# A change to a kernel

A Trainium2 kernel in Tile for eight cores. Each change is traced through the code before it is run; then its result is given, and at the end why.

## The inputs

From the reference program:

~~~python
kernel_name = 'mk_seq_preln_d1_jaxref_r8_11cc29'
~~~

The reference program's inputs, by name, type and shape, before any split over the cores:

~~~text
L0_attn_x: bfloat16 [4, 256, 512]
L0_attn_in_proj_w: bfloat16 [18560, 512]
L0_attn_conv_w: bfloat16 [10240, 1, 4]
L0_attn_conv_b: bfloat16 [10240]
L0_attn_dt_bias: bfloat16 [128]
L0_attn_A_log: bfloat16 [128]
L0_attn_D: bfloat16 [128]
L0_attn_norm_w: bfloat16 [8192]
L0_attn_out_proj_w: bfloat16 [512, 8192]
L0_ffn_w1: bfloat16 [1792, 512]
L0_ffn_w1_scale: bfloat16 [14, 4]
L0_ffn_w3: bfloat16 [1792, 512]
L0_ffn_w3_scale: bfloat16 [14, 4]
L0_ffn_w2: bfloat16 [512, 1792]
L0_ffn_w2_scale: bfloat16 [4, 14]
~~~

## The kernel

This version passes the check below.

~~~python
import numpy as np
import ml_dtypes
import concourse.bass as bass
import concourse.tile as tile
from concourse import mybir
BF = mybir.dt.bfloat16
F32 = mybir.dt.float32
ACT = mybir.ActivationFunctionType
ALU = mybir.AluOpType
ENG = mybir.EngineType
GROUPS = [list(range(8))]
def input_shard_spec():
    ab = ("core_a", "core_b")
    abh = ("core_a", "core_b", "hbm")
    return {
        "L0_attn_dt_bias": (abh,),
        "L0_attn_A_log": (abh,),
        "L0_attn_D": (abh,),
        "L0_attn_norm_w": (abh,),
        "L0_attn_out_proj_w": (None, abh),
        "L0_ffn_w1": ("hbm", ab),
        "L0_ffn_w1_scale": ("hbm", ab),
        "L0_ffn_w3": ("hbm", ab),
        "L0_ffn_w3_scale": ("hbm", ab),
        "L0_ffn_w2": (ab, "hbm"),
        "L0_ffn_w2_scale": (ab, "hbm"),
    }
def kernel(tc, ins, outs):
    from contextlib import ExitStack
    nc = tc.nc
    V, S, PE, G, SY = nc.vector, nc.scalar, nc.tensor, nc.gpsimd, nc.sync
    x = ins["L0_attn_x"].rearrange("b (z p) d -> p (b z) d", p=128)
    w_in = ins["L0_attn_in_proj_w"]
    out = outs[0]
    es = ExitStack()
    with es:
        cst = es.enter_context(tc.tile_pool(name="cst", bufs=1))
        wk = es.enter_context(tc.tile_pool(name="wk", bufs=2))
        dr = es.enter_context(tc.tile_pool(name="dr", bufs=1, space=bass.MemoryType.DRAM))
        ps = es.enter_context(tc.tile_pool(name="ps", bufs=1, space=bass.MemoryType.PSUM))
        es.enter_context(tc.manual_schedule(engines={ENG.Activation, ENG.PE, ENG.DVE, ENG.Pool}))
        cnt = {}
        def mm(shape, dt, name):
            return ps.tile(shape, dt, name=name, tag="mm", bufs=5)
        pid = nc.partition_id()
        idn = np.zeros((128, 192), dtype=np.float32)
        idn[:, 0:128] = np.eye(128)
        idn[0:64, 128:192] = np.eye(64)
        idn[64:128, 128:192] = np.eye(64)
        ident_d = nc.inline_tensor(idn.astype(ml_dtypes.bfloat16), name="ident_c")
        cm = np.zeros((128, 576), dtype=np.float32)
        cm[:, 0:128] = np.triu(np.ones((128, 128)))
        cm[0, 128:192] = 1
        cm[1, 192:256] = 1
        for r in range(8):
            for p in range(16):
                for t in range(4):
                    cm[16 * r + p, 256 + 64 * t + 16 * t + p] = 1
                for t in range(2):
                    cm[16 * r + p, 512 + 32 * t + 16 * t + p] = 1
        cm_d = nc.inline_tensor(cm.astype(ml_dtypes.bfloat16), name="cm_c")
        idf_d = nc.inline_tensor(np.eye(16, dtype=np.float32), name="idf_c")
        xa = cst.tile([128, 8, 512], BF, name="xa")
        SY.dma_start(out=xa[:, 0:2, :], in_=x[:, 0:2, :])
        idt = cst.tile([128, 192], BF, name="idt")
        G.dma_start(out=idt[:], in_=ident_d[:, :])
        ident, ident2 = idt[:, 0:128], idt[:, 128:192]
        wn = cst.tile([128, 18, 512], BF, name="wn")
        S.dma_start(out=wn[:, 0:2, :], in_=w_in[16384:18432].rearrange("(n g p) d -> g p n d", n=2, g=8)[bass.ds(pid, 1)].rearrange("g p n d -> (g p) n d"))
        wn_dt = cst.tile([16, 512], BF, name="wn_dt")
        S.dma_start(out=wn_dt[:], in_=w_in[bass.ds(pid * 16 + 18432, 16), :])
        SY.dma_start(out=xa[:, 2:4, :], in_=x[:, 2:4, :])
        cwr = cst.tile([64, 128, 4], BF, name="cwr")
        cwd = ins["L0_attn_conv_w"].rearrange("(n p) o k -> n p (o k)", p=128)
        cwh = ins["L0_attn_conv_w"].rearrange("(j a p) o k -> j a p (o k)", a=2, p=128)
        for a in range(2):
            S.dma_start(out=cwr[32 * a : 32 * a + 1], in_=cwd[bass.ds(pid + (64 + 8 * a), 1), :, :])
            S.dma_start(out=cwr[32 * a + 1 : 32 * a + 5], in_=cwh[bass.ds(pid * 4, 4), a])
        rows = cst.tile([20, 128], BF, name="rows")
        V.memset(rows[:], 0.0)
        cb = ins["L0_attn_conv_b"]
        G.dma_start(out=rows[8:10, :], in_=cb[8192:10240].rearrange("(a g q) -> g a q", a=2, g=8)[bass.ds(pid, 1)].rearrange("g a q -> (g a) q"))
        G.dma_start(out=rows[10:18, :], in_=cb.rearrange("(n p) -> n p", p=128)[bass.ds(pid * 8, 8), :])
        for i, nm in enumerate(("dt_bias", "A_log")):
            G.dma_start(out=rows[18 + i : 19 + i, 0:16], in_=ins[f"L0_attn_{nm}"].rearrange("(o h) -> o h", o=1))
        G.dma_start(out=rows[0:8, :], in_=ins["L0_attn_norm_w"].rearrange("(n p) -> n p", p=128))
        def ld_w(t0, n, base):
            SY.dma_start(out=wn[:, t0 : t0 + n, :], in_=w_in[bass.ds(pid * 1024 + base, 128 * n), :].rearrange("(n p) d -> p n d", p=128))
        ld_w(2, 2, 8192)
        ld_w(4, 2, 8192 + 256)
        ld_w(6, 2, 8192 + 512)
        ld_w(8, 2, 8192 + 768)
        ld_w(10, 4, 0)
        ld_w(14, 4, 512)
        cmt = cst.tile([128, 576], BF, name="cmt")
        SY.dma_start(out=cmt[:], in_=cm_d[:, :])
        SY.dma_start(out=xa[:, 4:8, :], in_=x[:, 4:8, :])
        d28 = cst.tile([2, 8], BF, name="d28")
        SY.dma_start(out=d28[:], in_=ins["L0_attn_D"].rearrange("(c h) -> h c", h=2))
        idf = cst.tile([16, 16], F32, name="idf")
        SY.dma_start(out=idf[:], in_=idf_d[:, :])
        nhalf = cst.tile([128, 1], F32, name="nhalf")
        G.memset(nhalf[:], -0.5)
        zer = cst.tile([128, 256], BF, name="zer")
        V.memset(zer[:], 1.0)
        ones = cst.tile([128, 1], BF, name="ones")
        G.memset(ones[:], 1.0)
        hps = [cst.tile([128, 2, 260], BF, name=f"hp{i}") for i in range(5)]
        for t in hps:
            G.memset(t[:, :, 0:4], 0.0)
        wdtT = cst.tile([128, 4, 16], BF, name="wdtT")
        def rsqrt_eps(dst, src, mul):
            n, p = dst.shape[1], dst.shape[0]
            tmp = wk.tile([128, 8], F32, name="rs_tmp", bufs=3)
            V.tensor_scalar(out=tmp[0:p, 0:n], in0=src, scalar1=mul, scalar2=1e-5, op0=ALU.mult, op1=ALU.add)
            G.tensor_tensor(out=dst, in0=tmp[0:p, 0:n], in1=nhalf[0:p, 0:1].to_broadcast([p, n]), op=ALU.pow)
        xnT, lnst = {}, {}
        def stat_z(b, z):
            if z == 0:
                lnst[b] = (wk.tile([128, 2, 2], F32, name="mv"), wk.tile([128, 2], F32, name="ln_rs"))
            mv, rs = lnst[b]
            st = wk.tile([128, 6], F32, name="bn_st")
            V.bn_stats(out=st[:], in_=xa[:, 2 * b + z, :])
            V.bn_aggr(out=mv[:, z, :], in_=st[:])
            if z == 1:
                rsqrt_eps(rs[:], mv[:, :, 1], 1.0)
        def ln_stat(b):
            stat_z(b, 0)
            stat_z(b, 1)
        xns = {}
        def ln_n(b):
            mv, rs = lnst[b]
            xns[b] = []
            for z in range(2):
                xn = wk.tile([128, 512], BF, name="xn")
                V.tensor_scalar(out=xn[:], in0=xa[:, 2 * b + z, :], scalar1=mv[:, z, 0:1], scalar2=rs[:, z : z + 1], op0=ALU.subtract, op1=ALU.mult)
                xns[b].append(xn)
        def ln_t(b):
            xT = wk.tile([128, 4, 256], BF, name="xT", bufs=3)
            pt = mm([128, 4, 256], BF, "ptx")
            for z in range(2):
                for k in range(4):
                    PE.transpose(pt[:, k, 128 * z : 128 * z + 128], xns[b][z][:, 128 * k : 128 * k + 128], ident)
            if b % 2:
                S.copy(out=xT[:], in_=pt[:])
            else:
                V.tensor_copy(out=xT[:], in_=pt[:])
            xnT[b] = xT
        WT = cst.tile([128, 4, 2304], BF, name="WT")
        def wtrans(e2, eng):
            pt = mm([128, 4, 256], BF, "ptw")
            for k in range(4):
                for e in range(2):
                    if e2 < 5:
                        o_ = pt[:, k, :].rearrange("p (e a q) -> p a e q", e=2, a=2)[:, e]
                    else:
                        o_ = pt[:, k, 128 * e : 128 * e + 128]
                    PE.transpose(o_, wn[:, 2 * e2 + e, 128 * k : 128 * k + 128], ident)
            if eng is S:
                S.copy(out=WT[:, :, 256 * e2 : 256 * e2 + 256], in_=pt[:])
            else:
                V.tensor_copy(out=WT[:, :, 256 * e2 : 256 * e2 + 256], in_=pt[:])
        warm = mm([128, 256], F32, "warm")
        for i in range(30):
            PE.matmul(warm[:], lhsT=zer[:, 0:128], rhs=zer[:], start=True, stop=True)
        stat_z(0, 0)
        stat_z(0, 1)
        stat_z(1, 0)
        ln_n(0)
        stat_z(1, 1)
        ln_t(0)
        wtrans(0, S)
        ptd = mm([128, 4, 16], BF, "ptd")
        for k in range(4):
            PE.transpose(ptd[:, k, :], wn_dt[:, 128 * k : 128 * k + 128], idt[0:16, 0:16])
        V.tensor_copy(out=wdtT[:], in_=ptd[:])
        wtrans(1, V)
        ptr = mm([128, 68], BF, "ptr")
        for k in range(4):
            for a in range(2):
                for e in range(2):
                    c0 = 20 + 12 * k + 6 * e
                    PE.transpose(ptr[64 * a : 64 * a + 64, c0 : c0 + 5], cwr[32 * a : 32 * a + 5, 64 * e : 64 * e + 64, k], idt[32 * a : 32 * a + 5, 32 * a : 32 * a + 5])
        PE.transpose(ptr[:, 0:20], rows[:], idt[0:20, 0:20])
        par = cst.tile([128, 68], F32, name="par")
        V.tensor_copy(out=par[:, 0:20], in_=ptr[:, 0:20])
        V.tensor_copy(out=par[:, 20:68].rearrange("p (n j) -> p n j", j=6)[:, :, 0:5], in_=ptr[:, 20:68].rearrange("p (n j) -> p n j", j=6)[:, :, 0:5])
        dgw = cst.tile([128, 10, 4, 64], BF, name="dgw")
        def mk_dgw(c):
            V.tensor_tensor(out=dgw[:, c], in0=ident2.unsqueeze(1).to_broadcast([128, 4, 64]),
                            in1=par[:, 20 + 6 * (c % 2) + c // 2 : 68 : 12].unsqueeze(2).to_broadcast([128, 4, 64]), op=ALU.mult)
        Acol = cst.tile([16, 1], F32, name="Acol")
        S.activation(Acol[:], par[0:16, 19:20], ACT.Exp)
        V.tensor_scalar(out=Acol[:], in0=Acol[:], scalar1=-1.0, scalar2=None, op0=ALU.mult)
        tri = cmt[:, 0:128]
        dtts, asums, Acs, ads, ALs = {}, {}, {}, {}, {}
        def dt_mm(b):
            pd = mm([16, 256], F32, "pd")
            for k in range(4):
                PE.matmul(pd[:], lhsT=wdtT[:, k, :], rhs=xnT[b][:, k, :], start=(k == 0), stop=(k == 3))
            dt_ = wk.tile([16, 256], F32, name="dt_", bufs=2)
            S.activation(dt_[:], pd[:], ACT.Softplus, bias=par[0:16, 18:19])
            Acs[b] = dt_
        def dt_a(b):
            dt_ = Acs[b]
            V.tensor_scalar(out=dt_[:], in0=dt_[:], scalar1=0.0, scalar2=100.0, op0=ALU.max, op1=ALU.min)
            dtb = wk.tile([16, 256], BF, name="dtb", bufs=2)
            V.tensor_copy(out=dtb[:], in_=dt_[:])
            V.tensor_scalar(out=dt_[:], in0=dt_[:], scalar1=Acol[:, 0:1], scalar2=None, op0=ALU.mult)
            Ac = wk.tile([16, 256], F32, name="Ac", bufs=2)
            V.tensor_tensor_scan(out=Ac[:], data0=zer[0:16, :], data1=dt_[:], initial=0.0, op0=ALU.mult, op1=ALU.add)
            ad = dr.tile([16, 256], F32, name=f"ad{b}")
            SY.dma_start(out=ad[:], in_=Ac[:])
            ads[b] = ad
            Acs[b] = (dtb, Ac)
        def dt_b(b):
            dtb, Ac = Acs[b]
            pdt = mm([128, 2, 16], BF, "pdt")
            pas = mm([128, 2, 16], F32, "pas")
            for tb in range(2):
                PE.transpose(pdt[:, tb, :], dtb[:, 128 * tb : 128 * tb + 128], idt[0:16, 0:16])
            for tb in range(2):
                PE.transpose(pas[:, tb, :], Ac[:, 128 * tb : 128 * tb + 128], idf[:])
            dtt = wk.tile([128, 2, 16], BF, name="dtt")
            V.tensor_copy(out=dtt[:], in_=pdt[:])
            dtts[b] = dtt
            asum = wk.tile([128, 2, 16], F32, name="asum")
            V.tensor_copy(out=asum[:], in_=pas[:])
            asums[b] = asum
        def al_dma(b):
            ALs[b] = []
            for q in range(2):
                al = cst.tile([128, 8, 256], F32, name=f"AL{q}_{b}", tag=f"AL{q}")
                SY.dma_start(out=al[:], in_=ads[b][8 * q : 8 * q + 8, :].partition_broadcast(128))
                ALs[b].append(al)
        hsTs, sgs, xchs = {}, {}, {}
        hpb = {}
        def proj(b, c0):
            pp = mm([128, 2, 256], F32, "pp")
            for i in range(2):
                c = c0 + i
                for k in range(4):
                    PE.matmul(pp[:, i, :], lhsT=WT[:, k, 128 * c : 128 * c + 128], rhs=xnT[b][:, k, :], start=(k == 0 and i == 0), stop=(k == 3), skip_group_check=True)
            return pp
        def a_proj(b, j):
            pp = proj(b, 2 * j)
            hp = hps[cnt.setdefault("hp", 0) % 5]
            cnt["hp"] += 1
            hpb[j] = hp
            if j % 2 == 0 if b == 0 else j % 4 == 1:
                V.tensor_copy(out=hp[:, :, 4:260], in_=pp[:])
            else:
                S.copy(out=hp[:, :, 4:260], in_=pp[:])
        def a_conv(b, js):
            hsT = hsTs[b]
            pcs = [ps.tile([128, 2, 256], F32, name=f"pc{a}", tag=f"pc{a}", bufs=1) for a in range(2)]
            for i, j in enumerate(js):
                for k in range(4):
                    for e in range(2):
                        for a in range(2):
                            PE.matmul(pcs[a][64 * e : 64 * e + 64, i, :], lhsT=dgw[64 * a : 64 * a + 64, 2 * j + e, k, :],
                                      rhs=hpb[j][64 * a : 64 * a + 64, e, 1 + k : 257 + k], start=(k == 0 and i == 0), stop=(k == 3), skip_group_check=True)
            for i, j in enumerate(js):
                for a in range(2):
                    c = 2 * j + a
                    S.activation(hsT[:, c, :], pcs[a][:, i, :], ACT.Silu, bias=par[:, 8 + c : 9 + c])
        def g_tile(b, j):
            pp = proj(b, 10 + 2 * j)
            S.activation(sgs[b][:, 2 * j : 2 * j + 2, :], pp[:], ACT.Silu)
        def xch_half(b, z):
            if z == 0:
                xchs[b] = wk.tile([128, 2, 16, 64], BF, name="xch", bufs=2)
            xch = xchs[b]
            pt = mm([128, 16, 64], BF, "ptx2")
            ptf = pt[:].rearrange("p h d -> p (h d)")
            for c in range(8):
                PE.transpose(ptf[:, 128 * c : 128 * c + 128], hsTs[b][:, 2 + c, 128 * z : 128 * z + 128], ident)
            V.tensor_tensor(out=xch[:, z], in0=pt[:], in1=dtts[b][:, z, :].unsqueeze(2).to_broadcast([128, 16, 64]), op=ALU.mult)
        def a_thunks(b):
            hsTs[b] = wk.tile([128, 10, 256], BF, name="hsT")
            sgs[b] = wk.tile([128, 8, 256], BF, name="sg")
            d = {f"P{j}": (lambda j=j: a_proj(b, j)) for j in range(5)}
            d.update(C01=lambda: a_conv(b, (0, 1)), C23=lambda: a_conv(b, (2, 3)), C4=lambda: a_conv(b, (4,)))
            d.update({f"G{j}": (lambda j=j: g_tile(b, j)) for j in range(4)})
            d.update({f"X{z}": (lambda z=z: xch_half(b, z)) for z in range(2)})
            return d
        def go(d, names):
            for n_ in names.split():
                d[n_]()
        A = {0: a_thunks(0)}
        a0 = A[0]
        mk_dgw(0)
        mk_dgw(1)
        dt_mm(0)
        go(a0, "P0")
        wtrans(2, S)
        mk_dgw(2)
        mk_dgw(3)
        go(a0, "P1")
        dt_a(0)
        ln_n(1)
        wtrans(3, V)
        dt_b(0)
        al_dma(0)
        ln_t(1)
        dt_mm(1)
        go(a0, "P2")
        go(a0, "C01")
        wtrans(4, S)
        mk_dgw(4)
        mk_dgw(5)
        go(a0, "P3")
        wtrans(5, V)
        mk_dgw(6)
        mk_dgw(7)
        go(a0, "P4")
        dt_a(1)
        go(a0, "C23")
        wtrans(6, S)
        mk_dgw(8)
        mk_dgw(9)
        go(a0, "G0")
        wtrans(7, V)
        go(a0, "G1 C4")
        wtrans(8, S)
        dt_b(1)
        go(a0, "G2 G3")
        won = cst.tile([128, 4, 1024], BF, name="won")
        SY.dma_start(out=won[:], in_=ins["L0_attn_out_proj_w"].rearrange("(n p) i -> p n i", p=128))
        w1a = cst.tile([128, 4, 128], BF, name="w1a")
        w1b = cst.tile([128, 3, 128], BF, name="w1b")
        w3n = cst.tile([128, 7, 128], BF, name="w3n")
        w2n = cst.tile([128, 7, 128], BF, name="w2n")
        w1v = ins["L0_ffn_w1"].rearrange("(n p) d -> p n d", p=128)
        SY.dma_start(out=w1a[:], in_=w1v[:, 0:4, :])
        SY.dma_start(out=w1b[:], in_=w1v[:, 4:7, :])
        SY.dma_start(out=w3n[:], in_=ins["L0_ffn_w3"].rearrange("(n p) d -> p n d", p=128))
        SY.dma_start(out=w2n[:], in_=ins["L0_ffn_w2"].rearrange("o (n f) -> o n f", n=7))
        scl = cst.tile([128, 3, 7], BF, name="scl")
        for i, nm in enumerate(("w1", "w3", "w2")):
            SY.dma_start(out=scl[:, i, :], in_=ins[f"L0_ffn_{nm}_scale"].rearrange("a b -> (a b)").partition_broadcast(128))
        NT, T0 = (4, 2, 2), (0, 4, 6)
        xo = [cst.tile([16 * NT[h], 512], BF, name=f"xo{h}") for h in range(3)]
        xr = ins["L0_attn_x"].rearrange("b (z r p) d -> (b z) r p d", z=2, r=8)
        for t in range(8):
            h, u = (0, t) if t < 4 else (t // 2 - 1, t % 2)
            SY.dma_start(out=xo[h][16 * u : 16 * u + 16, :], in_=xr[t, bass.ds(pid, 1), :, :].rearrange("r p d -> (r p) d"))
        pdc = mm([128, 8], F32, "pdc")
        PE.matmul(pdc[:], lhsT=cmt[0:2, 128:256], rhs=d28[:], start=True, stop=True)
        dcol = cst.tile([128, 8], F32, name="dcol")
        V.tensor_copy(out=dcol[:], in_=pdc[:])
        dgD = cst.tile([128, 8, 128], BF, name="dgD")
        WoT = cst.tile([128, 8, 512], BF, name="WoT")
        F3 = cst.tile([128, 8, 896], BF, name="F3")
        F2X = cst.tile([128, 7168], BF, name="F2X", tag="wn")
        F2 = F2X[:, 0:7168].rearrange("p (r f) -> p r f", r=8)
        fl = lambda t: t[:].rearrange("p j f -> p (j f)")
        def prep_wo(c):
            pt = mm([128, 512], BF, "pto")
            for o in range(4):
                PE.transpose(pt[:, 128 * o : 128 * o + 128], won[:, o, 128 * c : 128 * c + 128], ident)
            if c >= 6:
                S.activation(WoT[:, c, :], pt[:], ACT.Copy, scale=par[:, c : c + 1])
            else:
                V.tensor_scalar(out=WoT[:, c, :], in0=pt[:], scalar1=par[:, c : c + 1], scalar2=None, op0=ALU.mult)
            G.tensor_scalar(out=dgD[:, c, :], in0=ident, scalar1=dcol[:, c : c + 1], scalar2=None, op0=ALU.mult)
        def prep_t(i):
            pt = mm([128, 7, 128], BF, "ptf")
            srcs = ((w1a, 0, 4), (w1b, 4, 7)) if i == 0 else (((w3n, w2n)[i - 1], 0, 7),)
            for t, j0, j1 in srcs:
                for j in range(j0, j1):
                    PE.transpose(pt[:, j, :], t[:, j - j0, :], ident)
            for t, j0, j1 in srcs:
                V.tensor_tensor(out=t[:], in0=pt[:, j0:j1, :], in1=scl[:, i, j0:j1].unsqueeze(2).to_broadcast([128, j1 - j0, 128]), op=ALU.mult)
        F1 = []
        def gather(*pairs):
            with tc.collective(replica_groups=GROUPS, shared_outs=[p[0] for p in pairs], sems=1) as cc:
                (recv,) = cc.sems
                n = sum(cc.remote_dma_broadcast_einops(d_, fl(t), remote_sem=recv, repeat="R p f -> S p R f") for d_, t in pairs)
                cc.wait_inc(recv, n, acquire=[p[0] for p in pairs])
        def prep_f32():
            gather((F3[:], w3n), (F2, w2n))
        def prep_f1():
            F1.append(cst.tile([128, 8, 512], BF, name="F1a", tag="xa"))
            F1.append(cst.tile([128, 8, 384], BF, name="F1b", tag="won"))
            gather((F1[0][:], w1a), (F1[1][:], w1b))
        M0s, M1s = {}, {}
        def e_thunks(b):
            hsT = hsTs[b]
            d = {}
            cb0 = wk.tile([128, 256], BF, name="cb0")
            cb1 = wk.tile([128, 128], BF, name="cb1")
            M0 = [wk.tile([128, 8, 256], BF, name="M0", bufs=2) for _ in range(2)]
            M1 = [wk.tile([128, 8, 128], BF, name="M1", bufs=2) for _ in range(2)]
            M0s[b], M1s[b] = M0, M1
            asum = asums[b]
            Ds = {}
            def cb():
                pcb = mm([128, 384], F32, "pcb")
                PE.matmul(pcb[:, 0:256], lhsT=hsT[:, 0, 0:128], rhs=hsT[:, 1, :], start=True, stop=True, skip_group_check=True)
                PE.matmul(pcb[:, 256:384], lhsT=hsT[:, 0, 128:256], rhs=hsT[:, 1, 128:256], start=False, stop=True, skip_group_check=True)
                V.tensor_tensor(out=cb0[:, 0:128], in0=pcb[:, 0:128], in1=tri, op=ALU.mult)
                V.tensor_copy(out=cb0[:, 128:256], in_=pcb[:, 128:256])
                V.tensor_tensor(out=cb1[:], in0=pcb[:, 256:384], in1=tri, op=ALU.mult)
            def sub(u):
                if u > 5:
                    return
                q, i = divmod(u, 3)
                l0, sb = (0 if i == 0 else 128), (1 if i == 2 else 0)
                D = wk.tile([128, 8, 128], F32, name="Dt", bufs=4)
                Ds[u] = D
                G.tensor_tensor(out=D[:], in0=ALs[b][q][:, :, l0 : l0 + 128],
                                in1=asum[:, sb, 8 * q : 8 * q + 8].unsqueeze(2).to_broadcast([128, 8, 128]), op=ALU.subtract)
            def mul(o_, c_, w):
                V.tensor_tensor(out=o_, in0=o_, in1=c_.unsqueeze(1).to_broadcast([128, 8, w]), op=ALU.mult)
            def clamp(u):
                V.tensor_scalar(out=Ds[u][:], in0=Ds[u][:], scalar1=0.0, scalar2=None, op0=ALU.min)
            def e_(u):
                q, i = divmod(u, 3)
                o_ = (M0[q][:, :, 0:128], M0[q][:, :, 128:256], M1[q][:])[i]
                S.activation(o_, Ds[u][:], ACT.Exp)
                sub(u + 4)
                if i == 0 and q == 1:
                    mul(M1[0][:], cb1[:], 128)
                if i == 1:
                    clamp(u + 1)
                if i == 2:
                    if q == 0:
                        clamp(3)
                    mul(M0[q][:], cb0[:], 256)
                    if q == 1:
                        mul(M1[1][:], cb1[:], 128)
            d["CB"] = cb
            d.update({f"D{u}": (lambda u=u: sub(u)) for u in range(4)})
            d["D"] = lambda: clamp(0)
            d.update({f"E{u}": (lambda u=u: e_(u)) for u in range(6)})
            return d
        yrs = {}
        def y_thunks(b):
            hsT, sg, xch = hsTs[b], sgs[b], xchs[b]
            M0, M1 = M0s[b], M1s[b]
            g = sg
            pss = ps.tile([128, 2], F32, name="pss", tag="pss", bufs=1)
            def ss_mm(cp, g2):
                for i in range(2):
                    c = 2 * cp + i
                    for tb in range(2):
                        PE.matmul(pss[:, tb : tb + 1], lhsT=g2[:, i, 128 * tb : 128 * tb + 128], rhs=ones[:], start=(c == 0 and tb == 0), stop=(c == 7), skip_group_check=True)
            g2s = {}
            def y_(cp):
                py = ps.tile([128, 2, 256], F32, name="py", tag=f"pc{cp % 2}", bufs=1)
                for i in range(2):
                    c = 2 * cp + i
                    for hh in range(2):
                        PE.matmul(py[64 * hh : 64 * hh + 64, i, :], lhsT=dgD[:, c, 64 * hh : 64 * hh + 64], rhs=hsT[:, 2 + c, :], start=(i == 0), stop=False, skip_group_check=True)
                for i in range(2):
                    c = 2 * cp + i
                    for hh in range(2):
                        h = 2 * c + hh
                        PE.matmul(py[64 * hh : 64 * hh + 64, i, :], lhsT=xch[:, 0, h, :], rhs=M0[h // 8][:, h % 8, :], start=False, stop=False, skip_group_check=True)
                    for hh in range(2):
                        h = 2 * c + hh
                        PE.matmul(py[64 * hh : 64 * hh + 64, i, 128:256], lhsT=xch[:, 1, h, :], rhs=M1[h // 8][:, h % 8, :], start=False, stop=(i == 1), skip_group_check=True)
                gc = g[:, 2 * cp : 2 * cp + 2, :]
                V.tensor_tensor(out=gc, in0=py[:], in1=sg[:, 2 * cp : 2 * cp + 2, :], op=ALU.mult)
                g2 = wk.tile([128, 2, 256], BF, name="g2", bufs=2)
                V.tensor_tensor(out=g2[:], in0=gc, in1=gc, op=ALU.mult)
                g2s[cp] = g2
            ysend = wk.tile([128, 2, 512], BF, name="ysend", bufs=1)
            rstd = wk.tile([128, 2], F32, name="rstd")
            def s_(cp):
                ss_mm(cp, g2s[cp])
                if cp == 3:
                    rsqrt_eps(rstd[:], pss[:], 1.0 / 1024.0)
            def o_(tb):
                po = mm([128, 512], F32, "po")
                for c in range(8):
                    PE.matmul(po[:], lhsT=g[:, c, 128 * tb : 128 * tb + 128], rhs=WoT[:, c, :], start=(c == 0), stop=(c == 7))
                V.tensor_scalar(out=ysend[:, tb, :], in0=po[:], scalar1=rstd[:, tb : tb + 1], scalar2=None, op0=ALU.mult)
            def send():
                yrt = cst.tile([128, 2, 512], BF, name=f"yr{b}")
                yr = yrt[:]
                with tc.collective(replica_groups=GROUPS, shared_outs=[yr], sems=1) as cc:
                    (recv,) = cc.sems
                    inc = cc.remote_dma_broadcast_einops(
                        yr.rearrange("q z f -> q (z f)").rearrange_multi_partition("(R p) f -> R p f", R=8),
                        ysend[:].rearrange("q z f -> q (z f)").rearrange_multi_partition("(S p) f -> S p f", S=8),
                        remote_sem=recv, rearrange="R S p f -> S R p f")
                    cc.wait_inc(recv, inc, acquire=[yr])
                yrs[b] = yr
            d = {f"Y{i}": (lambda i=i: y_(i)) for i in range(4)}
            d.update({f"S{i}": (lambda i=i: s_(i)) for i in range(4)})
            d.update({f"O{i}": (lambda i=i: o_(i)) for i in range(2)})
            d["SEND"] = send
            return d
        osl = out.rearrange("b (z r p) d -> (b z) p r d", z=2, r=8)
        def ffn_gen(part):
            nt = NT[part]
            T = 16 * nt
            px = mm([T, 512], F32, "px")
            PE.matmul(px[:], lhsT=idt[0:T, 0:T], rhs=xo[part][:], start=True, stop=False)
            for u in range(nt):
                t = T0[part] + u
                c0 = 256 + 64 * u if part == 0 else 512 + 32 * u
                PE.matmul(px[:], lhsT=cmt[:, c0 : c0 + T], rhs=yrs[t // 2][:, t % 2, :], start=False, stop=(u == nt - 1))
            st = wk.tile([128, 6], F32, name="bn_st")
            V.bn_stats(out=st[0:T], in_=px[:])
            mv = wk.tile([128, 2], F32, name="mv2")
            V.bn_aggr(out=mv[0:T], in_=st[0:T])
            rs = wk.tile([128, 2], F32, name="ln_rs")
            rsqrt_eps(rs[0:T, 0:1], mv[0:T, 1:2], 1.0)
            x2 = wk.tile([128, 512], F32, name="x2", bufs=2)
            V.tensor_copy(out=x2[0:T], in_=px[:])
            yield
            xn = wk.tile([128, 512], BF, name="xn")
            V.tensor_scalar(out=xn[0:T], in0=x2[0:T], scalar1=mv[0:T, 0:1], scalar2=rs[0:T, 0:1], op0=ALU.subtract, op1=ALU.mult)
            yield
            ptx = mm([128, 4, T], BF, "ptx")
            for k in range(4):
                PE.transpose(ptx[:, k, :], xn[0:T, 128 * k : 128 * k + 128], idt[0:T, 0:T])
            x2T = wk.tile([128, 4, T], BF, name=f"x2T{part}", bufs=1)
            V.tensor_copy(out=x2T[:], in_=ptx[:])
            yield
            hT = wk.tile([128, 14, T], BF, name=f"hT{part}", tag=f"hT{part % 2}", bufs=1)
            for (a0, a1) in ((0, 7), (7, 14)):
                n = a1 - a0
                pg = mm([128, n, T], F32, "pg")
                pu = mm([128, n, T], F32, "pu")
                for p_ in (pg, pu):
                    for j in range(n):
                        for k in range(4):
                            if p_ is pu:
                                lw = F3[:, 2 * k + a0 // 7, 128 * j : 128 * j + 128]
                            elif j < 4:
                                lw = F1[0][:, 2 * k + a0 // 7, 128 * j : 128 * j + 128]
                            else:
                                lw = F1[1][:, 2 * k + a0 // 7, 128 * (j - 4) : 128 * (j - 4) + 128]
                            PE.matmul(p_[:, j, :], lhsT=lw, rhs=x2T[:, k, :], start=(j == 0 and k == 0), stop=(k == 3), skip_group_check=True)
                sgl = wk.tile([128, 512], BF, name="sgl")
                sv = sgl[:, 0 : n * T].rearrange("p (n t) -> p n t", n=n)
                S.activation(sv, pg[:], ACT.Silu)
                V.tensor_tensor(out=hT[:, a0:a1, :], in0=pu[:], in1=sv, op=ALU.mult)
                yield
            om = cst.tile([T, 512], BF, name=f"om{part}", tag=("wn_dt", "cwr")[part % 2])
            pf = mm([128, 4, T], F32, "pf")
            for o in range(4):
                for fb in range(14):
                    PE.matmul(pf[:, o, :], lhsT=F2[:, 2 * o + fb // 7, 128 * (fb % 7) : 128 * (fb % 7) + 128], rhs=hT[:, fb, :], start=(o == 0 and fb == 0), stop=(fb == 13), skip_group_check=True)
            yT = wk.tile([128, 4, T], BF, name=f"yT{part}", bufs=1)
            V.tensor_copy(out=yT[:], in_=pf[:])
            yield
            pfo = mm([T, 512], F32, "pfo")
            for o in range(4):
                PE.matmul(pfo[:, 128 * o : 128 * o + 128], lhsT=yT[:, o, :], rhs=ident, start=(o == 0), stop=True, skip_group_check=True)
            V.tensor_tensor(out=om[:], in0=pfo[:], in1=x2[0:T], op=ALU.add)
            oall = cst.tile([T, 8, 512], BF, name=f"oall{part}", tag=("WT", "AL0", "AL1")[part])
            with tc.collective(replica_groups=GROUPS, shared_outs=[oall[:]], sems=1) as cc:
                (recv,) = cc.sems
                inc = cc.remote_dma_broadcast_einops(oall[:], om[:], remote_sem=recv, repeat="R p f -> S p R f")
                cc.wait_inc(recv, inc, acquire=[oall[:]])
            for u in range(nt):
                SY.dma_start(out=osl[T0[part] + u], in_=oall[16 * u : 16 * u + 16, :, :])
            yield
        def seq(names, *ds):
            for n_ in names.split():
                for d in ds:
                    if n_ in d:
                        d[n_]()
                        break
                else:
                    raise KeyError(n_)
        wo = {f"W{c}": (lambda c=c: prep_wo(c)) for c in range(8)}
        wo.update({f"F{i}": (lambda i=i: prep_t(i)) for i in range(3)})
        E = {}
        A[1] = a_thunks(1)
        E[0] = e_thunks(0)
        misc = {"L2": lambda: ln_stat(2), "L3": lambda: ln_stat(3), "N2": lambda: ln_n(2), "N3": lambda: ln_n(3), "T2": lambda: ln_t(2), "T3": lambda: ln_t(3)}
        seq("D0 D1 D2 L2 D3 D CB P0 X0 E0 P1 X1 N2 E1 P2 W0 W1 E2 P3 W2 T2 E3 W3 W4 E4 P4 L3 W5 E5", misc, {k_: a0[k_] for k_ in ("X0", "X1")}, E[0], A[1], wo)
        al_dma(1)
        E[1] = e_thunks(1)
        seq("C01 W6 G0 W7 N3 C23 D0 G1 D1 F1 T3 G2 D2 C4 D3 F2 G3 X0 X1", A[1], E[1], wo, misc)
        prep_f32()
        dt_mm(2)
        dt_mm(3)
        ffn = [ffn_gen(p) for p in range(3)]
        def nx(p, n=1):
            for _ in range(n):
                next(ffn[p], None)
        for b in range(1, 4):
            last = b == 3
            if not last:
                A[b + 1] = a_thunks(b + 1)
            Yb = y_thunks(b - 1)
            Z = {"P0": lambda: nx(0, 1), "P1": lambda: nx(0, 1), "P2": lambda: None, "P3": lambda: None, "P4": lambda: None} if last else A[b + 1]
            dts = {"A2": lambda: dt_a(2) if b == 1 else None, "A3": lambda: dt_a(3) if b == 1 else None}
            seq("CB D Y0 E0 P0 Y1 E1 P1 Y2 S0 A2 E2 P2 Y3 S1 E3 P3 S2 A3 E4 P4 S3 O0 E5 O1 SEND", Z, E[b], Yb, dts)
            if b == 1:
                dt_b(2)
            if not last:
                al_dma(b + 1)
                E[b + 1] = e_thunks(b + 1)
            if b == 1:
                seq("C01 G0 C23 D0 G1 D1", A[2], E[2])
                dt_b(3)
                seq("C4 D2 F0 G2 D3 G3 X0 X1", A[2], wo, E[2])
                prep_f1()
            if b == 2:
                seq("C01 D0 D1", A[3], E[3])
                nx(0)
                seq("G0 C23 D2 D3", A[3], E[3])
                nx(0)
                seq("G1", A[3])
                nx(0)
                seq("C4 G2", A[3])
                nx(0)
                seq("G3 X0", A[3], E[3])
                nx(0)
                seq("X1", A[3], E[3])
        Y3 = y_thunks(3)
        go(Y3, "Y0 Y1 Y2 S0 Y3 S1 S2")
        nx(1)
        go(Y3, "S3 O0")
        nx(1)
        go(Y3, "O1 SEND")
        nx(1, 2)
        nx(2)
        nx(1, 2)
        nx(2, 3)
        nx(1, 2)
        nx(2, 9)
~~~

## The check

Each version is built for the chip and then run in the instruction-level simulator with its race detector on. The run must end, and the outputs must be finite and agree with the reference within bounds. A version can fail by a data race, a semaphore race, a deadlock, NaN or inf, wrong values, a read of memory that it has not written, or a refusal by the build. The simulator fills memory that was never written with NaN and refuses most reads of bytes that still belong to an earlier tile. Tile gives a tile its slot at its first write; tiles of one tag take their slots in the order in which the code first writes them, while other ready work may be reordered; a deadlock over slots is found when the kernel is built.

## Change 1, to the kernel above

~~~diff
--- before.py
+++ after.py
@@ -247,7 +247,7 @@
             hp = hps[cnt.setdefault("hp", 0) % 5]
             cnt["hp"] += 1
             hpb[j] = hp
-            if j % 2 == 0 if b == 0 else j % 4 == 1:
+            if b == 0 and j % 2 == 0:
                 V.tensor_copy(out=hp[:, :, 4:260], in_=pp[:])
             else:
                 S.copy(out=hp[:, :, 4:260], in_=pp[:])
@@ -420,19 +420,12 @@
                 o_ = (M0[q][:, :, 0:128], M0[q][:, :, 128:256], M1[q][:])[i]
                 S.activation(o_, Ds[u][:], ACT.Exp)
                 sub(u + 4)
-                if i == 0 and q == 1:
-                    mul(M1[0][:], cb1[:], 128)
-                if i == 1:
-                    clamp(u + 1)
-                if i == 2:
-                    if q == 0:
-                        clamp(3)
-                    mul(M0[q][:], cb0[:], 256)
-                    if q == 1:
-                        mul(M1[1][:], cb1[:], 128)
             d["CB"] = cb
             d.update({f"D{u}": (lambda u=u: sub(u)) for u in range(4)})
-            d["D"] = lambda: clamp(0)
+            d.update({f"K{u}": (lambda u=u: clamp(u)) for u in (0, 2, 3, 5)})
+            for q in range(2):
+                d[f"M0{q}"] = lambda q=q: mul(M0[q][:], cb0[:], 256)
+                d[f"M1{q}"] = lambda q=q: mul(M1[q][:], cb1[:], 128)
             d.update({f"E{u}": (lambda u=u: e_(u)) for u in range(6)})
             return d
         yrs = {}
@@ -575,10 +568,12 @@
         A[1] = a_thunks(1)
         E[0] = e_thunks(0)
         misc = {"L2": lambda: ln_stat(2), "L3": lambda: ln_stat(3), "N2": lambda: ln_n(2), "N3": lambda: ln_n(3), "T2": lambda: ln_t(2), "T3": lambda: ln_t(3)}
-        seq("D0 D1 D2 L2 D3 D CB P0 X0 E0 P1 X1 N2 E1 P2 W0 W1 E2 P3 W2 T2 E3 W3 W4 E4 P4 L3 W5 E5", misc, {k_: a0[k_] for k_ in ("X0", "X1")}, E[0], A[1], wo)
+        seq("D0 D1 D2 L2 D3 CB P0 K0 X0 E0 P1 X1 N2 E1 K2 P2 W0 W1 E2 P3 K3 M00 T2 W2 E3 W3 K5 P4 W4 E4 L3 M10 W5 E5", misc, {k_: a0[k_] for k_ in ("X0", "X1")}, E[0], A[1], wo)
         al_dma(1)
         E[1] = e_thunks(1)
-        seq("C01 W6 G0 W7 N3 C23 D0 G1 D1 F1 T3 G2 D2 C4 D3 F2 G3 X0 X1", A[1], E[1], wo, misc)
+        seq("C01 W6 G0 N3 CB W7 C23 D0 G1 D1 T3 D2", A[1], E[1], wo, misc)
+        seq("M01 M11", E[0])
+        seq("K0 G2 F1 C4 D3 F2 G3 X0 K2 X1 K3", A[1], E[1], wo, misc)
         prep_f32()
         dt_mm(2)
         dt_mm(3)
@@ -592,30 +587,32 @@
                 A[b + 1] = a_thunks(b + 1)
             Yb = y_thunks(b - 1)
             Z = {"P0": lambda: nx(0, 1), "P1": lambda: nx(0, 1), "P2": lambda: None, "P3": lambda: None, "P4": lambda: None} if last else A[b + 1]
-            dts = {"A2": lambda: dt_a(2) if b == 1 else None, "A3": lambda: dt_a(3) if b == 1 else None}
-            seq("CB D Y0 E0 P0 Y1 E1 P1 Y2 S0 A2 E2 P2 Y3 S1 E3 P3 S2 A3 E4 P4 S3 O0 E5 O1 SEND", Z, E[b], Yb, dts)
+            dts = {"A2": lambda: dt_a(2) if b == 1 else None, "AL": lambda: None if last else al_dma(b + 1)}
+            seq("Y0 E0 P0 Y1 A2 E1 P1 AL Y2 S0 E2 P2 M00 Y3 S1 E3 P3 K5 M10 E4 P4 S2 O0 S3 E5 O1 SEND", Z, E[b], Yb, dts)
             if b == 1:
+                dt_a(3)
                 dt_b(2)
-            if not last:
-                al_dma(b + 1)
-                E[b + 1] = e_thunks(b + 1)
+            if last:
+                break
+            E[b + 1] = e_thunks(b + 1)
+            go(A[b + 1], "C01")
+            go(E[b], "M01 M11")
             if b == 1:
-                seq("C01 G0 C23 D0 G1 D1", A[2], E[2])
                 dt_b(3)
-                seq("C4 D2 F0 G2 D3 G3 X0 X1", A[2], wo, E[2])
+                seq("D0 D1 G0 CB C23 D2 D3 K0 F0 G1 C4 G2 K2 G3 X0 K3 X1", A[2], E[2], wo)
                 prep_f1()
             if b == 2:
-                seq("C01 D0 D1", A[3], E[3])
                 nx(0)
-                seq("G0 C23 D2 D3", A[3], E[3])
+                seq("D0 D1 G0 CB C23 D2 D3 K0", A[3], E[3])
                 nx(0)
                 seq("G1", A[3])
                 nx(0)
-                seq("C4 G2", A[3])
+                seq("C4 G2 K2", A[3], E[3])
                 nx(0)
                 seq("G3 X0", A[3], E[3])
                 nx(0)
-                seq("X1", A[3], E[3])
+                seq("K3 X1", A[3], E[3])
+        go(E[3], "M01 M11")
         Y3 = y_thunks(3)
         go(Y3, "Y0 Y1 Y2 S0 Y3 S1 S2")
         nx(1)
~~~

### Trace

1. Diff by hunk.
 - `a_proj`: for b ≥ 1, the P1 copy moves from VectorE to ScalarE. It touches `hp` and an `mm` bank.
 - `e_`/`e_thunks`: inline `clamp` and `mul` calls leave `e_`. New keys K0, K2, K3, K5, M00, M01, M10, M11 replace them, and key `D` goes. Tiles: `Dt` (4 slots), `M0`, `M1`, `cb0`, `cb1` (2 each).
 - Pre-loop `seq` strings are reordered. CB, K0, K2, K3 for batch 1 move ahead of the loop, and M01 M11 of batch 0 come after D2 of batch 1.
 - Loop: CB and D leave the front, `AL` enters after P1, `dt_a(3)` moves behind SEND, and the tail becomes `P4 S2 O0 S3 E5 O1 SEND`. M01/M11 follow C01.
 - `go(E[3], "M01 M11")` is added before Y3.

2. `a_proj` copy. Can ScalarE holding P1 create a slot cycle? In the loop, ScalarE runs E0, P0 copy, E1, P1 copy, E2, P2 copy, E3. E0 writes `M0[0]` of batch b, whose slot is freed by Y1 of b-1 (`h // 8 == 0` means c = 0..3, cp 0 and 1). TensorE runs Y0, P0, Y1. P0 needs one of five `mm` banks, and the earlier holders are consumed before E0. Y1 takes `pc1`, last held by C4, whose Silu precedes E0. No cycle arises here.

3. Are all four clamps still placed between their subtraction and their Exp? Old clamps: 0 by `D`, 2 after E1, 3 after E2, 5 after E4. Batch 0: D0, K0, E0; D2, K2, E2; D3, K3, E3; D5 is issued inside E1, then K5, then E5. Batch 1: D0, D2, then K0; D3 before K2 and K3; K5 is in the loop after E3. Batches 2 and 3: K0, K2, K3 follow D0..D3, and K5 is again in the loop. Every one lands in its window.

4. Are the four products complete before Y reads them? Batch 0: M00 after E1, M10 after E2, then M01 and M11 after E5 and before the loop. Batches 1 and 2: M00 and M10 are in the loop, and M01 M11 are in `go(E[b], ...)`, which for b = 1 precedes Y of batch 1 at b = 2. Batch 3: the loop gives M00 and M10, `break` leaves, and `go(E[3], "M01 M11")` precedes Y3. Each product runs once.

5. `cb0`/`cb1`: CB of batch 1 runs while M01 M11 of batch 0 are pending. With two slots both live together. CB of batch 2 reuses batch 0's slot, whose last reader M01/M11 came before the loop. CB reads `hsT[:, 0]` and `hsT[:, 1]`, written by C01 (j = 0, a = 0, 1), and C01 stands ahead of every CB after the first. Those reads have their producers.

6. `AL` placement. `AL0` and `AL1` have one slot each in `cst`. Their readers are the six `sub` calls of E[b]; u = 4 is issued inside E0 and u = 5 inside E1. `AL` comes after E1, so no reader of the old tile is left behind it in the code. `ads[2]` is made by A2, which stands earlier in the same string, and `ads[3]` by `dt_a(3)` at b = 1. At b = 3 the lambda does nothing.

7. `dt_a(3)` after SEND, then `dt_b(2)`: `dtb` and `Ac` of batch 3 reuse batch 1's slots, freed by `dt_b(1)`. `asums[2]` is set before `E[2] = e_thunks(2)`, and `asums[3]` is set at b = 1 before `E[3]` is made at b = 2. The captures are valid.

8. Loop tail. Old: `S2 A3 E4 P4 S3 O0 E5 O1 SEND`. New: `E4 P4 S2 O0 S3 E5 O1 SEND`. What does O0 consume? `o_(0)` runs eight matmuls into `po`, reading `g` (all written by Y0..Y3, earlier) and `WoT`. Then `V.tensor_scalar(out=ysend[:, tb, :], in0=po[:], scalar1=rstd[:, tb : tb + 1], ...)` reads `rstd[:, 0:1]`.

9. Who writes `rstd`? It is allocated by `rstd = wk.tile([128, 2], F32, name="rstd")` in `y_thunks`. The only write is `rsqrt_eps(rstd[:], pss[:], 1.0 / 1024.0)` inside `s_`, under `if cp == 3`, thus in S3. At b = 1 the string calls S0, S1, S2, then O0, then S3. O0's VectorE read is therefore issued before this tile has any write.

10. Could dependency tracking repair the order? Tracking follows the order in which accesses are issued in the code, and a read with no earlier write has nothing to wait for. VectorE is in `manual_schedule`, so its order is kept. VectorE must pass O0's scale before S3's `tensor_scalar` on `pss`, and only after that does GpSimd's `pow` write `rstd`. On b = 1 the tile has no slot, since a slot comes with the first write, and no older `rstd` exists. The read is of memory never written. It recurs at b = 2 and b = 3, each with a fresh `rstd` tile.

11. Remaining places, briefly. The final part keeps `go(Y3, "S3 O0")`, so batch 3 has the right order. O1 follows S3 in the loop. `g2` has two slots: Y2's write waits for S0 and Y3's for S1, and both come on TensorE without needing a later VectorE result. S2 still reads slot content from Y2. `pss` spans S0..S3 in its own bank, and `po` sits in an `mm` bank, so O0 between S2 and S3 does not disturb the sum.

12. Weighing. The clamps, products, broadcast tiles and slots all close. The one fault is certain on every schedule: O0 reads `rstd[:, 0:1]` before S3 writes it, first at b = 1. The simulator's treatment of unwritten bytes makes this a read of memory never written; a refusal at build of a tile read before it has a slot is the nearest alternative, and NaN in `ysend` the next. The forecast is a failure by unwritten read.

Verdict before the run: it reads memory that it has not written, or goes out of bounds (chance of passing: 3 in 100).

### Result

The version read memory that it had not written, or went out of bounds.

~~~text
concourse.bass_interp.WorkerFailure: Worker process crashed during simulation: 3 (exit code 1)
Worker 3 raised RuntimeError: Attempt to read data for sbuf tensor rstd_1100 (id: 121) accessed memory that's uninitialized
~~~

## Trying a fix

Steps 9 and 10 found this: worker 3's uninitialized read of `rstd_1100` (id 121) is `o_`'s scaling, issued by `O0` ahead of the only write in `S3`. The repair puts `S3` before `O0`; the one loop string mends all three batches.

~~~diff
--- before.py
+++ after.py
@@ -589,5 +589,5 @@
             Z = {"P0": lambda: nx(0, 1), "P1": lambda: nx(0, 1), "P2": lambda: None, "P3": lambda: None, "P4": lambda: None} if last else A[b + 1]
             dts = {"A2": lambda: dt_a(2) if b == 1 else None, "AL": lambda: None if last else al_dma(b + 1)}
-            seq("Y0 E0 P0 Y1 A2 E1 P1 AL Y2 S0 E2 P2 M00 Y3 S1 E3 P3 K5 M10 E4 P4 S2 O0 S3 E5 O1 SEND", Z, E[b], Yb, dts)
+            seq("Y0 E0 P0 Y1 A2 E1 P1 AL Y2 S0 E2 P2 M00 Y3 S1 E3 P3 K5 M10 E4 P4 S2 S3 O0 E5 O1 SEND", Z, E[b], Yb, dts)
             if b == 1:
                 dt_a(3)
~~~

`S3` now issues the `pow` that fills both columns of `rstd` before either output scaling reads them. VectorE waits for that `pow` in `O0`, but GpSimd's earlier subtractions need only `E0` and `E1`, so no cycle arises. `pss` is complete at `S3`, and the bank count is unchanged. The remaining risk is a fault in the moved clamps, masks or `AL` loads hidden by the early stop; their producers and slots check out, so a pass is likely. Chance of passing: 91 in 100.

The patched version passed the check.

The pass confirms that putting the write of `rstd` before `O0` suffices, and that no second fault was hidden behind the early stop in the simulator; the patched version was not run on a chip. The patch cures the fault. It gives up one part of the change, `O0`'s eight matmuls ahead of `S3`. No other place needs mending: the final part already has `S3 O0`. The moved clamps and products passed only together with the rest.

## Why change 1 failed

The deciding rule, from the code and the result: a tile read issued before that tile's first write has nothing to wait for. The unchanged kernel has the same lines in `o_`; there `S3 O0` protected them. A chip would give wrong values (not run): the Trainium skill's page on PSUM gives VectorE and GpSimdE queues as strict FIFO, so `ysend[:, 0, :]` would be scaled by leftover bytes.

The trace in hindsight. Steps 8 to 10 decided it, and they hold. Recounted: the old clamps fall at `D`, E1, E2 and E4; `M0[0]` serves h below 8, so c 0 to 3; PSUM holds 5 + 1 + 1 + 1 = 8 banks.

The result settles the doubt of step 12: the build did not refuse the early read, and the simulator stopped at it before any NaN was reported. Steps 2 to 7 and 11 closed the clamps, products, `AL` slots and `g2`; the patched version keeps those lines and passed, which agrees with them. The wrong order of step 10 recurs at b = 2 and b = 3 by the code, but was not run on its own. Step 10 calls each a read of memory never written, which is too wide: `rstd` has the two slots of `wk`, so at b = 3 the slot holds what batch 0's tile left, and the read would take old bytes or be refused as belonging to an earlier tile.

To carry over. When a change reorders named thunks in a hand-scheduled string, list for each moved thunk every tile it reads or writes, per-partition scalar operands included, and check that each write still comes before the reads that need its value.
